# A change to a kernel

A Trainium2 kernel in Tile for eight cores. Each change is traced through the code before it is run; then its result is given, and at the end why.

## The reference

~~~python
import numpy as np
import jax
import jax.numpy as jnp
def _softmax(x, axis=-1):
    return jax.nn.softmax(x, axis=axis)
def _gelu(x):
    return jax.nn.gelu(x, approximate=True)
def _silu(x):
    return jax.nn.silu(x)
def _sigmoid(x):
    return jax.nn.sigmoid(x)
def _layernorm(x, axis=-1, eps=1e-05):
    m = jnp.mean(x, axis=axis, keepdims=True)
    v = jnp.var(x, axis=axis, keepdims=True)
    return (x - m) / jnp.sqrt(v + eps)
def _scatter_add(tgt, idx, src, axis=0):
    return tgt.at[idx].add(src)
def _segment_sum(src, seg, n):
    return jax.ops.segment_sum(src, seg, n)
kernel_name = 'mk_prb_d1_jaxref_r8_b68d18'
def setup_float32(seed: int=0):
    np.random.seed(seed)
    _w = jnp.asarray
    def _L0_attn_setup():
        import jax, jax.numpy as jnp
        import numpy as np
        INV_SQRT_M = 1.0 / np.sqrt(256.0).astype(np.float32)
        def _kernel_features(x, random_matrix):
            x_proj = jnp.einsum('bhsd,dm->bhsm', x, random_matrix)
            return (jax.nn.elu(x_proj) + 1.0) * INV_SQRT_M
        key = jax.random.key(0)
        ks = jax.random.split(key, 7)
        B, S, D, H, M = (4, 512, 128, 16, 32)
        hd = D // H
        std = 1.0 / np.sqrt(D)
        return {'x': jax.random.normal(ks[0], (B, S, D), jnp.float32), 'Wq': jax.random.normal(ks[1], (D, D), jnp.float32) * std, 'bq': jnp.zeros((D,), jnp.float32), 'Wk': jax.random.normal(ks[2], (D, D), jnp.float32) * std, 'bk': jnp.zeros((D,), jnp.float32), 'Wv': jax.random.normal(ks[3], (D, D), jnp.float32) * std, 'bv': jnp.zeros((D,), jnp.float32), 'Wo': jax.random.normal(ks[4], (D, D), jnp.float32) * std, 'bo': jnp.zeros((D,), jnp.float32), 'random_matrix': jax.random.normal(ks[5], (hd, M), jnp.float32)}
    _L0_attn_in = _L0_attn_setup()
    def _L0_ffn_setup():
        import jax, jax.numpy as jnp
        import numpy as np
        D = 128
        H = 512
        O = 128
        E = 8
        K = 2
        key = jax.random.key(0)
        ks = jax.random.split(key, 8)
        B, S = (2, 256)
        x = jax.random.normal(ks[0], (B, S, D), dtype=jnp.float32)
        s = 0.02
        Wr = jax.random.normal(ks[1], (D, E), dtype=jnp.float32) * s
        br = jnp.zeros((E,), dtype=jnp.float32)
        W1 = jax.random.normal(ks[2], (E, D, H), dtype=jnp.float32) * s
        b1 = jnp.zeros((E, H), dtype=jnp.float32)
        W2 = jax.random.normal(ks[3], (E, H, O), dtype=jnp.float32) * s
        b2 = jnp.zeros((E, O), dtype=jnp.float32)
        return {'x': x, 'Wr': Wr, 'br': br, 'W1': W1, 'b1': b1, 'W2': W2, 'b2': b2}
    _L0_ffn_in = _L0_ffn_setup()
    _d = {'L0_attn_x': _L0_attn_in['x'], 'L0_attn_Wq': _L0_attn_in['Wq'], 'L0_attn_bq': _L0_attn_in['bq'], 'L0_attn_Wk': _L0_attn_in['Wk'], 'L0_attn_bk': _L0_attn_in['bk'], 'L0_attn_Wv': _L0_attn_in['Wv'], 'L0_attn_bv': _L0_attn_in['bv'], 'L0_attn_Wo': _L0_attn_in['Wo'], 'L0_attn_bo': _L0_attn_in['bo'], 'L0_attn_random_matrix': _L0_attn_in['random_matrix'], 'L0_ffn_Wr': _L0_ffn_in['Wr'], 'L0_ffn_br': _L0_ffn_in['br'], 'L0_ffn_W1': _L0_ffn_in['W1'], 'L0_ffn_b1': _L0_ffn_in['b1'], 'L0_ffn_W2': _L0_ffn_in['W2'], 'L0_ffn_b2': _L0_ffn_in['b2']}
    _x0 = _d['L0_attn_x']
    _d['L0_attn_x'] = jax.random.normal(jax.random.fold_in(jax.random.key(0), 1), (16, 256, 128), dtype=_x0.dtype)
    del _x0
    return _d
def reference_float32(L0_attn_x, L0_attn_Wq, L0_attn_bq, L0_attn_Wk, L0_attn_bk, L0_attn_Wv, L0_attn_bv, L0_attn_Wo, L0_attn_bo, L0_attn_random_matrix, L0_ffn_Wr, L0_ffn_br, L0_ffn_W1, L0_ffn_b1, L0_ffn_W2, L0_ffn_b2):
    def _L0_attn_ref(x, Wq, bq, Wk, bk, Wv, bv, Wo, bo, random_matrix):
        import jax, jax.numpy as jnp
        import numpy as np
        INV_SQRT_M = 1.0 / np.sqrt(256.0).astype(np.float32)
        def _kernel_features(x, random_matrix):
            x_proj = jnp.einsum('bhsd,dm->bhsm', x, random_matrix)
            return (jax.nn.elu(x_proj) + 1.0) * INV_SQRT_M
        B, S, D = x.shape
        hd, M = random_matrix.shape
        H = D // hd
        q = (x @ Wq + bq).reshape(B, S, H, hd).transpose(0, 2, 1, 3)
        k = (x @ Wk + bk).reshape(B, S, H, hd).transpose(0, 2, 1, 3)
        v = (x @ Wv + bv).reshape(B, S, H, hd).transpose(0, 2, 1, 3)
        q_prime = _kernel_features(q, random_matrix)
        k_prime = _kernel_features(k, random_matrix)
        kv = jnp.einsum('bhsm,bhsd->bhmd', k_prime, v)
        k_sum = k_prime.sum(axis=2)
        out = jnp.einsum('bhsm,bhmd->bhsd', q_prime, kv)
        normalizer = jnp.einsum('bhsm,bhm->bhs', q_prime, k_sum)[..., None]
        normalizer = jnp.maximum(normalizer, 1e-06)
        out = out / normalizer
        out = out.transpose(0, 2, 1, 3).reshape(B, S, D)
        return out @ Wo + bo
    def _L0_ffn_ref(x, Wr, br, W1, b1, W2, b2):
        import jax, jax.numpy as jnp
        import numpy as np
        D = 128
        H = 512
        O = 128
        E = 8
        K = 2
        B, S, _ = x.shape
        T = B * S
        xf = x.reshape(T, D)
        logits = xf @ Wr + br
        topk_logits, topk_idx = jax.lax.top_k(logits, K)
        gates = jax.nn.softmax(topk_logits, axis=1)
        dense_gates = jnp.zeros((T, E), dtype=logits.dtype).at[jnp.arange(T)[:, None], topk_idx].set(gates)
        h = jax.nn.relu(jnp.einsum('td,edh->teh', xf, W1) + b1)
        y = jnp.einsum('teh,eho->teo', h, W2) + b2
        out = jnp.einsum('te,teo->to', dense_gates, y)
        return out.reshape(B, S, O)
    x = L0_attn_x
    xn = _layernorm(x, axis=-1)
    x = x + _L0_attn_ref(xn, L0_attn_Wq, L0_attn_bq, L0_attn_Wk, L0_attn_bk, L0_attn_Wv, L0_attn_bv, L0_attn_Wo, L0_attn_bo, L0_attn_random_matrix) + _L0_ffn_ref(xn, L0_ffn_Wr, L0_ffn_br, L0_ffn_W1, L0_ffn_b1, L0_ffn_W2, L0_ffn_b2)
    return x
_drawn_inputs = setup_float32
def setup_float32(seed=0):
    import zlib
    import numpy as np
    out = dict(_drawn_inputs(seed))
    spreads = {'L0_attn_bq': (0.0, 2.0),
     'L0_attn_bk': (0.0, 2.0),
     'L0_attn_bv': (0.0, 0.1),
     'L0_attn_bo': (0.0, 0.1),
     'L0_ffn_br': (0.0, 0.1),
     'L0_ffn_b1': (0.0, 0.382),
     'L0_ffn_b2': (0.0, 0.1)}
    factors = {'L0_attn_Wq': 3.366}
    for name, (base, spread) in spreads.items():
        noise = np.random.default_rng([zlib.crc32(name.encode()), seed]).standard_normal(out[name].shape)
        drawn = base * np.exp(spread * noise) if base else spread * noise
        out[name] = jnp.asarray(drawn.astype(out[name].dtype))
    for name, factor in factors.items():
        out[name] = (out[name] * factor).astype(out[name].dtype)
    return out
def setup_inputs():
    return {k: jnp.asarray(v).astype(jnp.bfloat16) for k, v in setup_float32(0).items()}
def reference(**inputs):
    out = reference_float32(**{k: v.astype(jnp.float32) for k, v in inputs.items()})
    return jax.tree.map(lambda v: v.astype(jnp.bfloat16), out)
~~~

## The kernel

This version passes the check below.

~~~python
import concourse.bass as bass
import concourse.tile as tile
from concourse import mybir
from concourse.libnrt import (
    PhysicalAddress,
    get_dma_mask_from_physical,
    logical_to_physical_core_id,
)
from concourse.kernels.custom_comms.operand import DstId, remote_transfer
ACT = mybir.ActivationFunctionType
OP = mybir.AluOpType
BF = mybir.dt.bfloat16
F32 = mybir.dt.float32
U16 = mybir.dt.uint16
POOL = mybir.EngineType.Pool
ENG = mybir.EngineType
E = 8
def input_shard_spec():
    return {"L0_attn_x": (("core_a", "core_b", "hbm"), None, None)}
def kernel(tc, ins, outs):
    nc = tc.nc
    x = ins["L0_attn_x"]
    out = outs[0]
    W1, W2 = ins["L0_ffn_W1"], ins["L0_ffn_W2"]
    b1, b2 = ins["L0_ffn_b1"], ins["L0_ffn_b2"]
    with (
        tc.sbuf_pool(name="const", bufs=1) as cp,
        tc.sbuf_pool(name="work", bufs=1) as wp,
        tc.sbuf_pool(name="hbuf", bufs=4) as hp,
        tc.psum_pool(name="big", bufs=3) as pb,
        tc.psum_pool(name="acc", bufs=1) as pa,
        tc.manual_schedule(engines={ENG.PE, ENG.Activation, ENG.DVE, ENG.Pool, ENG.SP}),
    ):
        def psum():
            return pb.tile([128, 2, 512], F32, name="big")
        def apsum():
            return pa.tile([128, 2, 512], F32, name="acc")
        R = ins["L0_attn_random_matrix"]
        x_sb = wp.tile([128, 2, 2, 128], BF, name="x_sb")
        wq = cp.tile([128, 128], BF, name="wq")
        wk = cp.tile([128, 128], BF, name="wk")
        rrep = cp.tile([128, 32], BF, name="rrep")
        wrv = cp.tile([128, 136], BF, name="wrv")
        wrvb = cp.tile([128, 136], BF, name="wrvb")
        w1 = cp.tile([128, E, 512], BF, name="w1")
        w1b = cp.tile([128, E, 512], BF, name="w1b")
        w2 = cp.tile([128, E, 4, 128], BF, name="w2")
        wo = cp.tile([128, 128], BF, name="wo")
        b2x = cp.tile([128, 128], BF, name="b2x")
        def load_w1(e0, n):
            es = slice(e0, e0 + n)
            nc.sync.dma_start(out=w1[0:127, es, :], in_=W1[es, 0:127, :].rearrange("e d h -> d e h"))
            nc.sync.dma_start(out=w1b[:, es, :], in_=W1[es, 127, :].partition_broadcast(128))
        def load_w2(e0, n):
            es = slice(e0, e0 + n)
            nc.sync.dma_start(out=w2[:, es], in_=W2[es].rearrange("e (p c) o -> p e c o", c=4))
        nc.sync.dma_start(out=x_sb[:], in_=x.rearrange("b (p i) d -> p b i d", i=2))
        nc.scalar.dma_start(out=rrep[:], in_=R[:, :].partition_broadcast(16))
        nc.scalar.dma_start(out=wk[:], in_=ins["L0_attn_Wk"][:, :])
        nc.scalar.preload_act_table_set("natural_log_exp_and_others")
        nc.sync.dma_start(out=wq[:], in_=ins["L0_attn_Wq"][:, :])
        nc.sync.dma_start(out=wrv[0:127, 0:8], in_=ins["L0_ffn_Wr"][0:127, :])
        nc.sync.dma_start(out=wrvb[:, 0:8], in_=ins["L0_ffn_Wr"][127, :].partition_broadcast(128))
        nc.sync.dma_start(out=wrv[0:127, 8:136], in_=ins["L0_attn_Wv"][0:127, :])
        nc.sync.dma_start(out=wrvb[:, 8:136], in_=ins["L0_attn_Wv"][127, :].partition_broadcast(128))
        load_w1(0, 2)
        load_w1(2, 2)
        load_w2(0, 4)
        load_w1(4, 4)
        load_w2(4, 4)
        ident = cp.tile([128, 128], BF, name="ident")
        nc.gpsimd.memset(ident[:], 1.0)
        nc.gpsimd.affine_select(out=ident[:], in_=ident[:], compare_op=OP.is_equal, fill=0.0, base=0, pattern=[[-1, 128]], channel_multiplier=1)
        wt = [cp.tile([128, 128], BF, name=f"wt{n}") for n in range(2)]
        nc.gpsimd.dma_start(out=wt[0][:, 127:128], in_=ins["L0_attn_bk"].rearrange("(p o) -> p o", o=1))
        smat = cp.tile([128, 128], BF, name="smat")
        nc.gpsimd.affine_select(out=smat[:], in_=ident[:], compare_op=OP.is_ge, fill=-1.0, base=126, pattern=[[0, 128]], channel_multiplier=-1)
        e127 = cp.tile([128, 1], F32, name="e127")
        epst = cp.tile([128, 1], F32, name="epst")
        neg1 = cp.tile([128, 1], F32, name="neg1")
        nc.gpsimd.memset(epst[:], 1e-5)
        nc.gpsimd.tensor_copy(e127[:], ident[:, 127:128])
        nc.gpsimd.memset(neg1[:], -1.0)
        bd = cp.tile([128, 16, 32], BF, name="bd")
        nc.gpsimd.affine_select(out=bd[:], in_=rrep[:].unsqueeze(1).broadcast_to([128, 16, 32]), compare_op=OP.is_ge, fill=0.0, base=0, pattern=[[-8, 16], [0, 32]], channel_multiplier=1)
        nc.gpsimd.affine_select(out=bd[:], in_=bd[:], compare_op=OP.is_ge, fill=0.0, base=7, pattern=[[8, 16], [0, 32]], channel_multiplier=-1)
        nc.gpsimd.dma_start(out=wt[1][:, 127:128], in_=ins["L0_attn_bq"].rearrange("(p o) -> p o", o=1))
        nc.gpsimd.dma_start(out=wrv[127:128, 0:8], in_=ins["L0_ffn_br"][None, :])
        nc.gpsimd.dma_start(out=wrv[127:128, 8:136], in_=ins["L0_attn_bv"][None, :])
        nc.gpsimd.dma_start(out=w1[127:128, :, :], in_=b1[:, :][None])
        iota8 = cp.tile([128, 8], U16, name="iota8")
        nc.gpsimd.iota(iota8[:], pattern=[[1, 8]], base=0, channel_multiplier=0, allow_small_or_imprecise_dtypes=True)
        hm4 = cp.tile([128, 4], BF, name="hm4")
        nc.gpsimd.memset(hm4[:], 1.0)
        nc.gpsimd.affine_select(out=hm4[:], in_=hm4[:], compare_op=OP.is_ge, fill=0.0, base=0, pattern=[[-32, 4]], channel_multiplier=1)
        nc.gpsimd.affine_select(out=hm4[:], in_=hm4[:], compare_op=OP.is_ge, fill=0.0, base=31, pattern=[[32, 4]], channel_multiplier=-1)
        nc.vector.memset(b2x[:], 0.0)
        gext = wp.tile([128, 4, 128], BF, name="gext")
        nc.vector.memset(gext[:], 0.0)
        nc.vector.memset(gext[:, :, 8:9], 1.0)
        xn = wp.tile([128, 4, 128], BF, name="xn")
        nc.vector.memset(xn[:, :, 127:128], 1.0)
        vext = wp.tile([128, 4, 16, 9], BF, name="vext")
        nc.vector.memset(vext[:, :, :, 8:9], 1.0)
        every = [wp.tile([128, 8, 256], BF, name=f"every{b}") for b in range(2)]
        xf = x_sb[:].rearrange("p b i d -> p (b i) d")
        st = wp.tile([128, 4, 6], F32, name="st")
        mv = wp.tile([128, 4, 2], F32, name="mv")
        rs = wp.tile([128, 4], F32, name="rs")
        xT = wp.tile([128, 512], BF, name="xT")
        def fold_t(n, w):
            pt = psum()
            nc.tensor.matmul(pt[:, 0, 0:128], lhsT=w[:], rhs=smat[:], start=True, stop=True)
            nc.scalar.copy(wt[n][:, 0:127], pt[:, 0, 0:127])
        def fold_m(n):
            pf = psum()
            nc.tensor.matmul(pf[:, 0, :], lhsT=wt[n][:], rhs=bd[:].rearrange("p h m -> p (h m)"), start=True, stop=True)
            f = cp.tile([128, 512], BF, name=f"wf{n}")
            nc.scalar.activation(f[:], pf[:, 0, :], ACT.Identity, bias=e127[:])
            return f
        def stats(b):
            for t in (2 * b, 2 * b + 1):
                nc.vector.bn_stats(out=st[:, t, :], in_=xf[:, t, :])
            for t in (2 * b, 2 * b + 1):
                nc.vector.bn_aggr(out=mv[:, t, :], in_=st[:, t, :])
            sl = slice(2 * b, 2 * b + 2)
            nc.scalar.activation(rs[:, sl], mv[:, sl, 1], ACT.Ln, bias=epst[:])
            nc.scalar.activation(rs[:, sl], rs[:, sl], ACT.Exp, scale=-0.5)
        def normalize(b):
            for t in (2 * b, 2 * b + 1):
                nc.vector.tensor_scalar(out=xn[:, t, 0:127], in0=xf[:, t, 0:127], scalar1=mv[:, t, 0:1], scalar2=rs[:, t : t + 1], op0=OP.subtract, op1=OP.mult)
            pt = apsum()
            ptb = pt[:].bitcast(BF)
            for i in range(2):
                nc.tensor.transpose(out=ptb[:, 0, i * 128 : i * 128 + 128], in_=xn[:, 2 * b + i, :], identity=ident[:])
            nc.vector.tensor_copy(xT[:, b * 256 : b * 256 + 256], ptb[:, 0, 0:256])
        stats(0)
        stats(1)
        fold_t(0, wk)
        normalize(0)
        fold_t(1, wq)
        wkf = fold_m(0)
        normalize(1)
        nc.vector.tensor_sub(wrv[0:127, :], wrv[0:127, :], wrvb[0:127, :])
        pl = apsum()
        for t in range(4):
            nc.tensor.matmul(pl[:, 0, t * 8 : t * 8 + 8], lhsT=xT[:, t * 128 : t * 128 + 128], rhs=wrv[:, 0:8], start=True, stop=True)
        lg = pl[:, 0, 0:32].rearrange("p (t e) -> p t e", e=8)
        mx = wp.tile([128, 4, 8], F32, name="mx")
        mi = wp.tile([128, 4, 8], U16, name="mi")
        for t in range(4):
            nc.vector.max(out=mx[:, t, :], in_=lg[:, t, :])
        g12 = wp.tile([128, 4, 2], F32, name="g12")
        dd = wp.tile([128, 4], F32, name="dd")
        nc.vector.tensor_sub(dd[:], mx[:, :, 1], mx[:, :, 0])
        nc.scalar.activation(dd[:], dd[:], ACT.Exp)
        wqf = fold_m(1)
        for t in range(4):
            nc.vector.max_index(out=mi[:, t, :], in_max=mx[:, t, :], in_values=lg[:, t, :])
        dp = wp.tile([128, 4], F32, name="dp")
        nc.vector.tensor_scalar(out=dp[:], in0=dd[:], scalar1=1.0, scalar2=None, op0=OP.add)
        nc.vector.reciprocal(g12[:, :, 0], dp[:])
        nc.vector.tensor_mul(g12[:, :, 1], g12[:, :, 0], dd[:])
        gm = wp.tile([128, 4, 2, 8], F32, name="gm")
        nc.vector.tensor_tensor(out=gm[:], in0=iota8[:].unsqueeze(1).unsqueeze(1).broadcast_to([128, 4, 2, 8]), in1=mi[:, :, 0:2].unsqueeze(3).broadcast_to([128, 4, 2, 8]), op=OP.is_equal)
        nc.vector.tensor_tensor(out=gm[:], in0=gm[:], in1=g12[:].unsqueeze(3).broadcast_to([128, 4, 2, 8]), op=OP.mult)
        nc.vector.tensor_add(gext[:, :, 0:8], gm[:, :, 0, :], gm[:, :, 1, :])
        kp = wp.tile([128, 4, 512], BF, name="kp")
        qp = wp.tile([128, 4, 512], BF, name="qp")
        def phi(dst, src):
            e = hp.tile([128, 2, 512], BF, name="e")
            nc.scalar.activation(e[:], src, ACT.Exp, bias=neg1[:])
            nc.vector.scalar_tensor_tensor(out=dst, in0=e[:], scalar=1.0, in1=src, op0=OP.min, op1=OP.max)
        def kproj(b):
            pk = psum()
            for i in range(2):
                t = 2 * b + i
                nc.tensor.matmul(pk[:, i, :], lhsT=xT[:, t * 128 : t * 128 + 128], rhs=wkf[:], start=True, stop=True)
            phi(kp[:, 2 * b : 2 * b + 2, :], pk[:])
        def qproj(gg):
            pq = psum()
            for j in range(2):
                g = 2 * gg + j
                nc.tensor.matmul(pq[:, j, :], lhsT=wqf[:, g * 128 : g * 128 + 128], rhs=xT[:], start=True, stop=True)
            phi(qp[:, 2 * gg : 2 * gg + 2, :], pq[:])
        kproj(0)
        kproj(1)
        pv = psum()
        for t in range(4):
            nc.tensor.matmul(pv[:, 0, t * 128 : t * 128 + 128], lhsT=xT[:, t * 128 : t * 128 + 128], rhs=wrv[:, 8:136], start=True, stop=True)
        nc.scalar.copy(vext[:, :, :, 0:8], pv[:, 0, :].rearrange("p (t h d) -> p t h d", t=4, d=8))
        pt = apsum()
        ptb = pt[:].bitcast(BF)
        for t in range(4):
            nc.tensor.transpose(out=ptb[:, 0, t * 128 : t * 128 + 128], in_=gext[:, t, :], identity=ident[:])
        gT = wp.tile([128, 512], BF, name="gT")
        nc.vector.tensor_copy(gT[:], ptb[:, 0, 0:512])
        G1 = wp.tile([128, E, 256], BF, name="G1")
        gdram = nc.dram_tensor("gdram", [8, 256], BF)
        nc.sync.dma_start(out=gdram[:, :], in_=gT[0:8, 256:512])
        nc.sync.dma_start(out=G1[:], in_=gdram[:, :].partition_broadcast(128))
        nc.sync.dma_start(out=wo[:], in_=ins["L0_attn_Wo"][:, :])
        nc.sync.dma_start(out=b2x[0:8, :], in_=b2[:, :])
        nc.sync.dma_start(out=b2x[8:9, :], in_=ins["L0_attn_bo"][None, :])
        xg = wp.tile([128, 2, E, 256], BF, name="xg")
        ND = 8
        diag = wp.tile([128, 2, ND, 128], BF, name="diag")
        def make_diag(e):
            nc.gpsimd.affine_select(
                out=diag[:, :, e, :],
                in_=gext[:, 0:2, e : e + 1].broadcast_to([128, 2, 128]),
                compare_op=OP.is_equal, fill=0.0, base=0, pattern=[[0, 2], [-1, 128]], channel_multiplier=1,
            )
        def xg_diag(e0, n, on_act, pool=psum):
            pg = pool()
            pgv = pg[:].rearrange("p a (c t) -> p (a c) t", c=2)
            for j in range(n):
                for i in range(2):
                    nc.tensor.matmul(pgv[:, j, i * 128 : i * 128 + 128], lhsT=xn[:, i, :], rhs=diag[:, i, e0 + j, :], start=True, stop=True)
            if on_act:
                nc.scalar.copy(xg[:, 0, e0 : e0 + n, :], pgv[:, 0:n, :])
            else:
                nc.vector.tensor_copy(xg[:, 0, e0 : e0 + n, :], pgv[:, 0:n, :])
        def w1sub(eng, e):
            eng.tensor_sub(w1[0:127, e, :], w1[0:127, e, :], w1b[0:127, e, :])
        w1sub(nc.vector, 0)
        w1sub(nc.vector, 1)
        for e in range(4):
            make_diag(e)
        w1sub(nc.gpsimd, 2)
        w1sub(nc.gpsimd, 3)
        for e in range(4, 8):
            make_diag(e)
        for e in range(4, 8):
            w1sub(nc.gpsimd, e)
        for b in range(2):
            nc.gpsimd.memset(every[b][:], 0.0)
        accs = {}
        w1v = w1[:].rearrange("p e (h c) -> p e h c", c=4)
        def up(b, e, on_act):
            ph = psum()
            phv = ph[:].rearrange("p a (c t) -> p (a c) t", c=2)
            src = xg[:, b, e, :] if on_act or b == 0 else xT[:, 256:512]
            for c in range(4):
                nc.tensor.matmul(phv[:, c, :], lhsT=w1v[:, e, :, c], rhs=src, start=True, stop=True)
            h = hp.tile([128, 4, 256], BF, name="h")
            if on_act:
                nc.scalar.activation(h[:], phv[:], ACT.Relu)
            elif b == 0:
                nc.vector.tensor_scalar(out=h[:], in0=phv[:], scalar1=0.0, scalar2=None, op0=OP.max)
            else:
                nc.vector.scalar_tensor_tensor(out=h[:], in0=phv[:], scalar=0.0, in1=G1[:, e, :].unsqueeze(1).broadcast_to([128, 4, 256]), op0=OP.max, op1=OP.mult)
            return h
        def down(b, e, h, i, first=False, last=False):
            for c in range(4):
                nc.tensor.matmul(accs[b][:, i, 0:128], lhsT=h[:, c, i * 128 : i * 128 + 128], rhs=w2[:, e, c, :], start=(first and c == 0), stop=(last and c == 3))
        def new_acc(b):
            accs[b] = pa.tile([128, 2, 512], F32, name="acc")
        def bias(b):
            for i in range(2):
                t = 2 * b + i
                nc.tensor.matmul(accs[b][:, i, 0:128], lhsT=gT[:, t * 128 : t * 128 + 128], rhs=b2x[:], start=False, stop=False)
        def gate_x(b, e0, n):
            nc.vector.tensor_tensor(
                out=xg[:, b, e0 : e0 + n, :],
                in0=G1[:, e0 : e0 + n, :],
                in1=xT[:, b * 256 : b * 256 + 256].unsqueeze(1).broadcast_to([128, n, 256]),
                op=OP.mult,
            )
        vf = vext[:].rearrange("p t h d -> p t (h d)")
        kvm = wp.tile([128, 8, 4, 9], BF, name="kvm")
        kvf = kvm[:].rearrange("p n h d -> p n (h d)")
        def kv():
            pkv = psum()
            for b in range(2):
                for g in range(4):
                    o = (b * 4 + g) * 36
                    for i in range(2):
                        t = 2 * b + i
                        nc.tensor.matmul(pkv[:, 0, o : o + 36], lhsT=kp[:, t, g * 128 : g * 128 + 128], rhs=vf[:, t, g * 36 : g * 36 + 36], start=(i == 0), stop=(i == 1))
            nc.vector.tensor_tensor(
                out=kvm[:],
                in0=pkv[:, 0, 0:288].rearrange("p (n h d) -> p n h d", n=8, d=9),
                in1=hm4[:].unsqueeze(1).unsqueeze(3).broadcast_to([128, 8, 4, 9]),
                op=OP.mult,
            )
        aT = wp.tile([128, 512], BF, name="aT")
        ans = {}
        def attn_num(b):
            pat = psum()
            for i in range(2):
                t = 2 * b + i
                for g in range(4):
                    nc.tensor.matmul(pat[:, i, g * 36 : g * 36 + 36], lhsT=qp[:, g, t * 128 : t * 128 + 128], rhs=kvf[:, b * 4 + g, :], start=True, stop=True)
            pav = pat[:, :, 0:144].rearrange("p i (h d) -> p i h d", d=9)
            nm = wp.tile([128, 2, 16], F32, name=f"nm{b}")
            nc.vector.tensor_scalar(out=nm[:], in0=pav[:, :, :, 8], scalar1=256e-6, scalar2=None, op0=OP.max)
            nc.vector.reciprocal(nm[:], nm[:])
            an = wp.tile([128, 2, 16, 8], BF, name=f"an{b}")
            nc.vector.tensor_tensor(out=an[:], in0=pav[:, :, :, 0:8], in1=nm[:].unsqueeze(3).broadcast_to([128, 2, 16, 8]), op=OP.mult)
            ans[b] = an
        def attn_T(b):
            an = ans[b]
            pt = psum()
            ptb = pt[:].bitcast(BF)
            for i in range(2):
                nc.tensor.transpose(out=ptb[:, 0, i * 128 : i * 128 + 128], in_=an[:, i].rearrange("p h d -> p (h d)"), identity=ident[:])
            nc.scalar.copy(aT[:, b * 256 : b * 256 + 256], ptb[:, 0, 0:256])
        def attn_out(b):
            for i in range(2):
                t = 2 * b + i
                nc.tensor.matmul(accs[b][:, i, 0:128], lhsT=aT[:, t * 128 : t * 128 + 128], rhs=wo[:], start=False, stop=False)
        groups = [list(range(8))]
        outv = out.rearrange("(r b) (p i) d -> b p r (i d)", b=2, i=2)
        def finish_half(cc, b):
            ob = wp.tile([128, 2, 128], BF, name=f"ob{b}")
            nc.vector.tensor_tensor(out=ob[:], in0=accs[b][:, :, 0:128], in1=x_sb[:, b], op=OP.add)
            obf = ob[:].rearrange("p i d -> p (i d)")
            for arm in tc.SwitchCoreId([POOL], n=256):
                base = arm.logical - arm.logical % 8
                phys = [logical_to_physical_core_id(base + r, arm.node_id_4, trn_type="TRN2") for r in range(8)]
                masks = [get_dma_mask_from_physical(p, phys[0]) for p in phys]
                r = arm.logical % 8
                if r == 0:
                    total = sum(bin(m).count("1") for m in masks[1:])
                    cc.wait_entry_barrier(synchronizes=[every[b][:]])
                    cc.wait_inc(cc.sems[b], total, acquire=[every[b][:]])
                else:
                    dst = PhysicalAddress.from_phys(phys[0])
                    cc.remote_dma_fused([
                        remote_transfer(
                            dst_ids=[DstId(rid=dst.rid, pnc=dst.pnc)],
                            dma_engine_mask=masks[r],
                            remote_sem=cc.sems[b].sem,
                            src=obf,
                            dst=every[b][:, r, :],
                        )
                    ])
            nc.sync.dma_start(out=outv[b, :, 0, :], in_=obf)
            nc.sync.dma_start(out=outv[b, :, 1:8, :], in_=every[b][:, 1:8, :])
        with tc.collective(replica_groups=groups, shared_outs=[every[0][:], every[1][:]], sems=2) as cc:
            hs = {}
            def dn(b, e, **kw):
                for i in range(2):
                    down(b, e, hs[b, e], i, **kw)
            def u(b, e, on_act):
                hs[b, e] = up(b, e, on_act)
            xg_diag(0, 2, True, apsum)
            u(0, 0, True)
            qproj(0)
            xg_diag(2, 2, False, apsum)
            u(0, 1, True)
            new_acc(0)
            dn(0, 0, first=True)
            qproj(1)
            u(0, 2, True)
            dn(0, 1)
            xg_diag(4, 4, True)
            u(0, 3, True)
            kv()
            dn(0, 2)
            u(0, 4, False)
            bias(0)
            dn(0, 3)
            attn_num(0)
            u(0, 5, True)
            dn(0, 4)
            u(0, 6, False)
            attn_num(1)
            dn(0, 5)
            attn_T(0)
            u(0, 7, True)
            gate_x(1, 0, 1)
            gate_x(1, 2, 2)
            dn(0, 6)
            attn_T(1)
            u(1, 1, False)
            attn_out(0)
            u(1, 0, True)
            dn(0, 7, last=True)
            finish_half(cc, 0)
            u(1, 2, True)
            new_acc(1)
            dn(1, 1, first=True)
            u(1, 4, False)
            dn(1, 0)
            bias(1)
            attn_out(1)
            gate_x(1, 5, 3)
            u(1, 3, True)
            dn(1, 2)
            u(1, 6, False)
            dn(1, 4)
            u(1, 5, True)
            dn(1, 3)
            u(1, 7, True)
            dn(1, 6)
            for i in range(2):
                down(1, 5, hs[1, 5], i)
                down(1, 7, hs[1, 7], i, last=True)
            finish_half(cc, 1)
~~~

## The check

Each version is built for the chip and then run in the instruction-level simulator with its race detector on. The run must end, and the outputs must be finite and agree with the reference within bounds. A version can fail by a data race, a semaphore race, a deadlock, NaN or inf, wrong values, a read of memory that it has not written, or a refusal by the build. The simulator fills memory that was never written with NaN and refuses most reads of bytes that still belong to an earlier tile. Tile gives a tile its slot at its first write; tiles of one tag take their slots in the order in which the code first writes them, while other ready work may be reordered; a deadlock over slots is found when the kernel is built.

## Change 1, to the kernel above

~~~diff
--- before.py
+++ after.py
@@ -63,9 +63,13 @@
         nc.sync.dma_start(out=wrvb[:, 0:8], in_=ins["L0_ffn_Wr"][127, :].partition_broadcast(128))
         nc.sync.dma_start(out=wrv[0:127, 8:136], in_=ins["L0_attn_Wv"][0:127, :])
         nc.sync.dma_start(out=wrvb[:, 8:136], in_=ins["L0_attn_Wv"][127, :].partition_broadcast(128))
+        nc.sync.dma_start(out=w1[127:128, :, :], in_=b1[:, :][None])
         load_w1(0, 2)
         load_w1(2, 2)
         load_w2(0, 4)
+        nc.sync.dma_start(out=wo[:], in_=ins["L0_attn_Wo"][:, :])
+        nc.sync.dma_start(out=b2x[0:8, :], in_=b2[:, :])
+        nc.sync.dma_start(out=b2x[8:9, :], in_=ins["L0_attn_bo"][None, :])
         load_w1(4, 4)
         load_w2(4, 4)
         ident = cp.tile([128, 128], BF, name="ident")
@@ -81,19 +85,20 @@
         nc.gpsimd.memset(epst[:], 1e-5)
         nc.gpsimd.tensor_copy(e127[:], ident[:, 127:128])
         nc.gpsimd.memset(neg1[:], -1.0)
+        nc.gpsimd.dma_start(out=wt[1][:, 127:128], in_=ins["L0_attn_bq"].rearrange("(p o) -> p o", o=1))
+        nc.gpsimd.dma_start(out=wrv[127:128, 0:8], in_=ins["L0_ffn_br"][None, :])
+        nc.gpsimd.dma_start(out=wrv[127:128, 8:136], in_=ins["L0_attn_bv"][None, :])
         bd = cp.tile([128, 16, 32], BF, name="bd")
         nc.gpsimd.affine_select(out=bd[:], in_=rrep[:].unsqueeze(1).broadcast_to([128, 16, 32]), compare_op=OP.is_ge, fill=0.0, base=0, pattern=[[-8, 16], [0, 32]], channel_multiplier=1)
         nc.gpsimd.affine_select(out=bd[:], in_=bd[:], compare_op=OP.is_ge, fill=0.0, base=7, pattern=[[8, 16], [0, 32]], channel_multiplier=-1)
-        nc.gpsimd.dma_start(out=wt[1][:, 127:128], in_=ins["L0_attn_bq"].rearrange("(p o) -> p o", o=1))
-        nc.gpsimd.dma_start(out=wrv[127:128, 0:8], in_=ins["L0_ffn_br"][None, :])
-        nc.gpsimd.dma_start(out=wrv[127:128, 8:136], in_=ins["L0_attn_bv"][None, :])
-        nc.gpsimd.dma_start(out=w1[127:128, :, :], in_=b1[:, :][None])
         iota8 = cp.tile([128, 8], U16, name="iota8")
         nc.gpsimd.iota(iota8[:], pattern=[[1, 8]], base=0, channel_multiplier=0, allow_small_or_imprecise_dtypes=True)
         hm4 = cp.tile([128, 4], BF, name="hm4")
         nc.gpsimd.memset(hm4[:], 1.0)
         nc.gpsimd.affine_select(out=hm4[:], in_=hm4[:], compare_op=OP.is_ge, fill=0.0, base=0, pattern=[[-32, 4]], channel_multiplier=1)
         nc.gpsimd.affine_select(out=hm4[:], in_=hm4[:], compare_op=OP.is_ge, fill=0.0, base=31, pattern=[[32, 4]], channel_multiplier=-1)
+        zero = cp.tile([128, 512], BF, name="zero")
+        nc.vector.memset(zero[:], 0.0)
         nc.vector.memset(b2x[:], 0.0)
         gext = wp.tile([128, 4, 128], BF, name="gext")
         nc.vector.memset(gext[:], 0.0)
@@ -103,6 +108,11 @@
         vext = wp.tile([128, 4, 16, 9], BF, name="vext")
         nc.vector.memset(vext[:, :, :, 8:9], 1.0)
         every = [wp.tile([128, 8, 256], BF, name=f"every{b}") for b in range(2)]
+        def warm(n):
+            pw = apsum()
+            for j in range(n):
+                nc.tensor.matmul(pw[:, j % 2, :], lhsT=zero[:, 0:128], rhs=zero[:], start=True, stop=True)
+        warm(7)
         xf = x_sb[:].rearrange("p b i d -> p (b i) d")
         st = wp.tile([128, 4, 6], F32, name="st")
         mv = wp.tile([128, 4, 2], F32, name="mv")
@@ -185,23 +195,6 @@
             phi(qp[:, 2 * gg : 2 * gg + 2, :], pq[:])
         kproj(0)
         kproj(1)
-        pv = psum()
-        for t in range(4):
-            nc.tensor.matmul(pv[:, 0, t * 128 : t * 128 + 128], lhsT=xT[:, t * 128 : t * 128 + 128], rhs=wrv[:, 8:136], start=True, stop=True)
-        nc.scalar.copy(vext[:, :, :, 0:8], pv[:, 0, :].rearrange("p (t h d) -> p t h d", t=4, d=8))
-        pt = apsum()
-        ptb = pt[:].bitcast(BF)
-        for t in range(4):
-            nc.tensor.transpose(out=ptb[:, 0, t * 128 : t * 128 + 128], in_=gext[:, t, :], identity=ident[:])
-        gT = wp.tile([128, 512], BF, name="gT")
-        nc.vector.tensor_copy(gT[:], ptb[:, 0, 0:512])
-        G1 = wp.tile([128, E, 256], BF, name="G1")
-        gdram = nc.dram_tensor("gdram", [8, 256], BF)
-        nc.sync.dma_start(out=gdram[:, :], in_=gT[0:8, 256:512])
-        nc.sync.dma_start(out=G1[:], in_=gdram[:, :].partition_broadcast(128))
-        nc.sync.dma_start(out=wo[:], in_=ins["L0_attn_Wo"][:, :])
-        nc.sync.dma_start(out=b2x[0:8, :], in_=b2[:, :])
-        nc.sync.dma_start(out=b2x[8:9, :], in_=ins["L0_attn_bo"][None, :])
         xg = wp.tile([128, 2, E, 256], BF, name="xg")
         ND = 8
         diag = wp.tile([128, 2, ND, 128], BF, name="diag")
@@ -347,6 +340,20 @@
                 hs[b, e] = up(b, e, on_act)
             xg_diag(0, 2, True, apsum)
             u(0, 0, True)
+            pv = psum()
+            for t in range(4):
+                nc.tensor.matmul(pv[:, 0, t * 128 : t * 128 + 128], lhsT=xT[:, t * 128 : t * 128 + 128], rhs=wrv[:, 8:136], start=True, stop=True)
+            nc.scalar.copy(vext[:, :, :, 0:8], pv[:, 0, :].rearrange("p (t h d) -> p t h d", t=4, d=8))
+            pt = apsum()
+            ptb = pt[:].bitcast(BF)
+            for t in range(4):
+                nc.tensor.transpose(out=ptb[:, 0, t * 128 : t * 128 + 128], in_=gext[:, t, :], identity=ident[:])
+            gT = wp.tile([128, 512], BF, name="gT")
+            nc.vector.tensor_copy(gT[:], ptb[:, 0, 0:512])
+            G1 = wp.tile([128, E, 256], BF, name="G1")
+            gdram = nc.dram_tensor("gdram", [8, 256], BF)
+            nc.sync.dma_start(out=gdram[:, :], in_=gT[0:8, 256:512])
+            nc.sync.dma_start(out=G1[:], in_=gdram[:, :].partition_broadcast(128))
             qproj(0)
             xg_diag(2, 2, False, apsum)
             u(0, 1, True)
~~~

### Trace

1. Hunks in order.
 (a) SP queue: the `w1[127:128, :, :]` load from `b1` now comes before `load_w1(0, 2)`. The loads of `wo`, `b2x[0:8]` and `b2x[8:9]` now sit between `load_w2(0, 4)` and `load_w1(4, 4)`.
 (b) Pool queue: the loads of `wt[1]` column 127 and `wrv` row 127 now precede the `bd` selects. The `b1` load leaves this queue.
 (c) DVE: a new tile `zero` [128, 512] BF and its memset, just before `nc.vector.memset(b2x[:], 0.0)`.
 (d) PE: `warm(7)`, seven matmuls into a tile of tag "acc".
 (e) The pv, vext, gT, G1 and gdram block leaves the place after `kproj(1)`, and the three SP loads disappear from there.
 (f) The block reappears in the collective after `u(0, 0, True)`.

2. Hunk (a), `w1` row 127. Does it overlap another writer? `load_w1` writes `w1[0:127, es, :]`, and `w1sub` reads and writes `[0:127, e, :]`. Partition 127 has only the `b1` writer. Shapes are [1, 8, 512] on both sides, a plain bf16 copy with no cast, so SP may issue it. The matmul in `up` reads all 128 partitions through `w1v`, after this write in the code, so the dependency still exists. Closed by the disjoint partition ranges.

3. Hunk (a), `wo`. The only writer is the moved DMA, and the reader is `attn_out`, far below. Nothing else writes the tile: no memset covers `wo`. An earlier write to a tile of a bufs=1 pool under its own name costs nothing.

4. Hunk (a), `b2x`. Who writes those bytes, and in which order? In the old text, the first writer was `nc.vector.memset(b2x[:], 0.0)`, then, after `kproj(1)`, the DMAs `b2x[0:8, :]` from `b2` and `b2x[8:9, :]` from `bo`. Final contents: rows 0 to 7 hold `b2`, row 8 holds `bo`, rows 9 to 127 are zero.
 In the new text the two DMAs stand in the SP section, before `ident` is even created. The diff leaves `nc.vector.memset(b2x[:], 0.0)` in its place, right after the new `zero` memset. The memset covers [128, 128], including rows 0 to 8.

5. Could the memset still execute first? Tile tracks write-after-write dependencies in traced order, so the memset, traced after the two DMAs, waits for both completions and then writes zeros over rows 0 to 8. No line writes `b2x` again: hunk (e) removes the two later loads, and hunk (f) does not restore them. Hence `b2x` is all zero when `bias(0)` and `bias(1)` read it.
 Is this a race instead? The same tile handle carries both accesses, so they are ordered, and the simulator has nothing unordered to report. It is not an unwritten read either, as all 128 rows hold finite zeros.

6. What does that do to the result? `bias(b)` accumulates `gT.T @ b2x` into `accs[b]`. `gT` rows 0 to 7 are the gates and row 8 is the 1.0 from `gext[:, :, 8:9]`. The product should be sum of gate times `b2`, plus `bo`. Now it adds 0.
 The set-up draws `b2` and `bo` as 0.1 times unit normal noise. With two gates near one half, the first part has a spread near 0.07, and `bo` adds 0.1, so each output misses about 0.12 in root mean square. The output includes x with unit spread. Rounding to bf16 is around 0.004 near 1, so the error is some thirty times that. The bounds are not printed, but a systematic loss of two bias inputs is of the size they must see if those inputs are to matter.

7. Could the DVE wait from step 5 deadlock? The memset waits for SP DMAs. The SP DMAs before it (x, wq, wrv, wrvb, b1, w1, w1b, w2, wo, b2x) wait on no DVE product: all fill fresh tiles. The DVE then goes on to `gext` and the rest. It is only a delay.

8. Hunk (b). Do `wt[1][:, 127:128]` and `wrv[127:128, ...]` collide with others? `fold_t` writes `wt[n][:, 0:127]`; the `wrv` loads and the `tensor_sub` cover partitions 0 to 126. `bd` reads only `rrep`. Order among the moved instructions does not matter, and every reader (`fold_m(1)`, pl, pv) comes later.

9. Hunks (c) and (d). `zero` is [128, 512] bf16, 1 KiB per partition, a small growth. `warm` uses `lhsT=zero[:, 0:128]` [128, 128] and `rhs` [128, 512]: 512 fp32 outputs fill exactly one 2 KiB bank, and `j % 2` alternates the two banks of the tile. All seven have `start=True`, so nothing accumulates from an earlier value. Repeated PE writes to one bank from one row tile, as here, are in order: the Trainium skill's PSUM page says matmuls start and complete in program order. The tile is never read; its release depends on the matmuls, and the next "acc" tile is `normalize(0)`'s `pt`. PSUM stays 3×2 + 1×2 = 8 banks.

10. Hunks (e) and (f), names. `up` with `on_act=True`, b=0 uses `xg` and touches neither `G1` nor `gT`, and it is the only call before the block. `bias`, `gate_x` and the `b == 1` branch of `up` run later, when the closure variables exist. `vf` is only a view of `vext`, and `kv()` is called after the copy.

11. Slots. "acc" first writes from `pl` to `new_acc(0)`, in order: pl, `xg_diag(0, 2)`, the moved `pt`, `xg_diag(2, 2)`, then `new_acc(0)`. Each is drained by an ACT or DVE copy that stands before the next: the ACT copy to `xg`, then `tensor_copy` to `gT`, then `tensor_copy` to `xg`. "big" takes ph of `u(0, 0)`, pv, then the two `qproj(0)` style tiles; pv is drained by the ACT copy after the Relu. No consumer depends on a later producer, so no cycle appears.

12. The `gdram` write then read: the same DRAM handle, traced in order on SP, with the read after the write as before. `gT` is written in full [128, 512] before its rows 0 to 7 are sent. `vext` column 8 is set early and columns 0 to 7 are written before `kv()`.

13. Weighing. Only step 5 survives, and it holds on every schedule: the memset that prepared `b2x` now erases the biases loaded ahead of it. All values stay finite and the run should end, so the forecast is an output that differs from the reference by the missing `b2` and `bo` terms.

Verdict before the run: it gives wrong values (chance of passing: 4 in 100).

### Result

The version gave wrong values.

~~~text
AssertionError: relative error 1.154101e-01 > 2e-2
assert 0.11541006581673241 < 0.02
~~~

## Trying a fix

Step 5 found this fault: `nc.vector.memset(b2x[:], 0.0)` is traced after the two moved `b2x` loads and erases rows 0 to 8. The relative error of 0.1154 against the bound 2e-2 fits step 6's missing `b2` and `bo`. The memset must precede both loads.

~~~diff
--- before.py
+++ after.py
@@ -55,4 +55,5 @@
             es = slice(e0, e0 + n)
             nc.sync.dma_start(out=w2[:, es], in_=W2[es].rearrange("e (p c) o -> p e c o", c=4))
+        nc.vector.memset(b2x[:], 0.0)
         nc.sync.dma_start(out=x_sb[:], in_=x.rearrange("b (p i) d -> p b i d", i=2))
         nc.scalar.dma_start(out=rrep[:], in_=R[:, :].partition_broadcast(16))
@@ -100,5 +101,4 @@
         zero = cp.tile([128, 512], BF, name="zero")
         nc.vector.memset(zero[:], 0.0)
-        nc.vector.memset(b2x[:], 0.0)
         gext = wp.tile([128, 4, 128], BF, name="gext")
         nc.vector.memset(gext[:], 0.0)
~~~

The memset now comes first on DVE and waits for nothing; both `b2x` loads follow it in the code, so they wait for it and their rows survive until `bias(0)` and `bias(1)`. No tile, count or byte of space is added. The remaining risk is a second fault in the moved block or in `warm(7)`, which the values error could have hidden; steps 9 to 12 found none there. Chance of passing: 90 in 100.

The patched version passed the check.

The run confirms that the new write order of `b2x` removes the wrong values, and the check found no second fault behind them; the patched version was not run on a chip. The patch cures the fault and keeps every move of the change. It gives up that the two `b2x` loads, and with them the loads behind them on the SP queue, now wait for an early memset. Placing the memset right before the moved `wo` load would order them the same way.

## Why change 1 failed

Tile orders overlapping writes of one tile as the code writes them, so a later memset of the whole tile wins over earlier loads of its rows. In the passing kernel the same memset stood before the same two loads, and that protected them. A chip would compute the same wrong values, since the waits that Tile emits enforce this very order (not run).

The trace in hindsight. Step 5 decided it, and the passing run of the patched version bears it out. Step 6's 0.12 recounts correctly; its remark that the bounds are not printed is settled by the bound in the message.

Step 11 is false twice: "the two `qproj(0)` style tiles" should be one, since `qproj` calls `psum()` once for both `j`; and "Each is drained by an ACT or DVE copy" fails for `pl`, which `nc.vector.max` and `nc.vector.max_index` read. Step 8's "`bd` reads only `rrep`" is false for the second select, which has `in_=bd[:]`. None touches the verdict. The patched version keeps the other moves and passed, which supports closing them.

To carry over. When a change moves a write of a tile, check whether another write of the same bytes, such as a memset of the whole tile, which used to come first, now follows it in the code: Tile will keep that order faithfully and erase the data.
